# A change to a kernel

A Trainium2 kernel in raw Bass. Each change is traced through the code before it is run; then its result is given, and at the end why.

## The inputs

From the reference program:

~~~python
kernel_name = 'mk_adaln_d1_jaxref_r2_3463e7'
_drawn_inputs = setup_inputs
def setup_inputs(seed: int=0):
    np.random.seed(seed)
    _w = jnp.asarray
    def _L0_attn_setup():
        import jax, jax.numpy as jnp
        import numpy as np
        D_MODEL = 512
        N_HEAD = 16
        SEG = 128
        HEAD_DIM = D_MODEL // N_HEAD
        SCALE = 1.0 / HEAD_DIM ** 0.5
        key = jax.random.key(seed)
        ks = jax.random.split(key, 9)
        B, L, D = (4, 2048, D_MODEL)
        s = 1.0 / np.sqrt(D)
        x = jax.random.normal(ks[0], (B, L, D), dtype=jnp.float32)
        Wq = jax.random.uniform(ks[1], (D, D), jnp.float32, -s, s)
        bq = jax.random.uniform(ks[2], (D,), jnp.float32, -s, s)
        Wk = jax.random.uniform(ks[3], (D, D), jnp.float32, -s, s)
        bk = jax.random.uniform(ks[4], (D,), jnp.float32, -s, s)
        Wv = jax.random.uniform(ks[5], (D, D), jnp.float32, -s, s)
        bv = jax.random.uniform(ks[6], (D,), jnp.float32, -s, s)
        Wo = jax.random.uniform(ks[7], (D, D), jnp.float32, -s, s)
        bo = jax.random.uniform(ks[8], (D,), jnp.float32, -s, s)
        return {'x': x, 'Wq': Wq, 'bq': bq, 'Wk': Wk, 'bk': bk, 'Wv': Wv, 'bv': bv, 'Wo': Wo, 'bo': bo}
    _L0_attn_in = _L0_attn_setup()
    def _L0_ffn_setup():
        import jax, jax.numpy as jnp
        import numpy as np
        B, S, D, H, E = (8, 1024, 512, 2048, 16)
        key = jax.random.key(seed)
        ks = jax.random.split(key, 4)
        sd = 1.0 / np.sqrt(D).astype(np.float32)
        sh = 1.0 / np.sqrt(H).astype(np.float32)
        return {'x': jax.random.normal(ks[0], (B, S, D), jnp.float32), 'Wg': jax.random.normal(ks[1], (D, E), jnp.float32) * sd, 'bg': jnp.zeros((E,), jnp.float32), 'W1': jax.random.normal(ks[2], (E, D, H), jnp.float32) * sd, 'b1': jnp.zeros((E, H), jnp.float32), 'W2': jax.random.normal(ks[3], (E, H, D), jnp.float32) * sh, 'b2': jnp.zeros((E, D), jnp.float32)}
    _L0_ffn_in = _L0_ffn_setup()
    _L0_c = _w((lambda *s: np.random.randn(*s).astype(np.float32) * 0.05)(4, 512))
    _L0_wmod = _w((lambda *s: np.random.randn(*s).astype(np.float32) * 0.05)(512, 6 * 512) * 512 ** (-0.5))
    _d = {'L0_attn_x': _L0_attn_in['x'], 'L0_attn_Wq': _L0_attn_in['Wq'], 'L0_attn_bq': _L0_attn_in['bq'], 'L0_attn_Wk': _L0_attn_in['Wk'], 'L0_attn_bk': _L0_attn_in['bk'], 'L0_attn_Wv': _L0_attn_in['Wv'], 'L0_attn_bv': _L0_attn_in['bv'], 'L0_attn_Wo': _L0_attn_in['Wo'], 'L0_attn_bo': _L0_attn_in['bo'], 'L0_ffn_Wg': _L0_ffn_in['Wg'], 'L0_ffn_bg': _L0_ffn_in['bg'], 'L0_ffn_W1': _L0_ffn_in['W1'], 'L0_ffn_b1': _L0_ffn_in['b1'], 'L0_ffn_W2': _L0_ffn_in['W2'], 'L0_ffn_b2': _L0_ffn_in['b2'], 'L0_c': _L0_c, 'L0_wmod': _L0_wmod}
    _x0 = _d['L0_attn_x']
    _d['L0_attn_x'] = jax.random.normal(jax.random.fold_in(jax.random.key(seed), 1), (4, 2048, 512), dtype=_x0.dtype)
    del _x0
    return _d
def setup_inputs(seed=0):
    import zlib
    import numpy as np
    out = dict(_drawn_inputs(seed))
    spreads = {'L0_ffn_bg': (0.0, 0.466), 'L0_ffn_b1': (0.0, 0.8), 'L0_ffn_b2': (0.0, 0.8)}
    factors = {'L0_attn_bq': 25.503, 'L0_attn_bk': 64.0, 'L0_attn_bv': 6.748, 'L0_attn_bo': 7.74}
    for name, (base, spread) in spreads.items():
        noise = np.random.default_rng([zlib.crc32(name.encode()), seed]).standard_normal(out[name].shape)
        drawn = base * np.exp(spread * noise) if base else spread * noise
        out[name] = jnp.asarray(drawn.astype(out[name].dtype))
    for name, factor in factors.items():
        out[name] = (out[name] * factor).astype(out[name].dtype)
    return out
~~~

## The kernel

This version passes the check below. Parts that the changes do not touch are left out, as marked.

~~~python
from contextlib import ExitStack
import concourse.bass as bass
from concourse import mybir
F32 = mybir.dt.float32
F32R = mybir.dt.float32r
BF16 = mybir.dt.bfloat16
I32 = mybir.dt.int32
ACT = mybir.ActivationFunctionType
ALU = mybir.AluOpType
AX_X = mybir.AxisListType.X
P = 128
GS = 4
ROWS = GS * P
# ... lines 14 to 20 left out
SA, CA, GA, SB, CB, GB, VC = range(7)
class Group:
    def __init__(self, half, par):
        self.half, self.par, self.n = half, par, half * 2 + par
    def plus(self, k):
        q = self.par + k
        return Group(self.half + q // 2, q % 2)
def build_block(nc, x, wq, bq, wk, bk, wv, bv, wo, bo, wg, bg, w1, b1, w2, b2, cond, wmod, out):
    NBATCH, L, D = x.shape
    T = NBATCH * L
    KC = D // P
    NG = T // ROWS
    GPB = L // ROWS
    NSEG = T // P
    E = wg.shape[1]
    H = w1.shape[2]
    CAP = -(-T // E)
    HB = 512
    NB = H // HB
    HC = HB // P
# ... lines 41 to 43 left out
    mod_dram = nc.dram_tensor("mod_rows", (NBATCH, 7, D), F32, kind="Internal").ap()
    qc_dram = nc.dram_tensor("query_consts", (NBATCH, 1), F32, kind="Internal").ap()
# ... lines 46 to 48 left out
    KB = 1024
# ... lines 50 to 52 left out
    cursor = [base]
# ... lines 54 to 59 left out
    def keep(name, shape, dt):
        t, end = at(name, shape, dt, cursor[0])
        cursor[0] = end + (-end) % 32
        return t
# ... lines 64 to 68 left out
    def over(start, *tensors):
        made = []
        for name, shape, dt in tensors:
            t, start = at(name, shape, dt, start)
            made.append(t)
        return made
    ident = keep("ident", [P, P], F32)
# ... lines 76 to 80 left out
    b1_col = keep("b1_col", [P, E * H // P], F32)
# ... lines 82 to 84 left out
    mod_col = keep("mod_col", [P, 2, KC, NBATCH], F32)
    u_col = keep("u_col", [P, KC], F32)
    bias_col = keep("bias_col", [P, 3 * KC], F32)
# ... lines 88 to 97 left out
    (LG_MX, V_MIN, RANK, OVER, SLOT_A, SLOT_B, TILE, LG_SUM, MX, MXC, NEGB, PSUMS, PREC, VE1, MN1, RS1, NR1,
     VE2, MN2, RS2, NR2, QC, QCS, QRAW) = (per_tok[:, i, :] for i in range(24))
    stats = [keep(f"stats{i}", [P, GS, 6], F32) for i in range(2)]
# ... lines 101 to 107 stand in the diff
    q_const_g = keep("q_const_g", [NSEG, 1], F32)
    one_row = keep("one_row", [1, NSEG], F32)
    tok_h = keep("tok_h", [P, GS], I32)
# ... lines 111 to 113 left out
    r_m, r_v, r_xa, r_ht, r_split, r_xr = (region(16) for _ in range(6))
    r_gt, r_u, r_h2, r_h2t, r_p = region(8), region(16), region(16), region(8), region(6)
    r_tab, r_raw0 = region(32), region(8)
    full = [P, KC, D]
    m_hi, m_lo = over(r_m, ("m_hi", full, F32R), ("m_lo", full, F32R))
    v_hi, v_lo = over(r_v, ("v_hi", full, F32R), ("v_lo", full, F32R))
    xa = over(r_xa, ("xa0", full, F32), ("xa1", full, F32))
    ht = over(r_ht, ("ht0", full, F32), ("ht1", full, F32))
    ht_hi, ht_lo = over(r_split, ("ht_hi", full, F32R), ("ht_lo", full, F32R))
    xr = over(r_xr, ("xr0", full, F32), ("xr1", full, F32))
    gt, = over(r_gt, ("gt", full, F32))
# ... lines 125 to 128 left out
    prob, pt_hi, pt_lo = over(r_p, ("prob", seg_sq, F32), ("pt_hi", seg_sq, F32R), ("pt_lo", seg_sq, F32R))
    batch_rows = [P, NBATCH, D]
# ... lines 131 to 150 stand in the diff
        + over(r_ht, ("raw3", full, F32))
    w1_hi, w1_lo, w2_hi, w2_lo = [None] * 2, [None] * 2, [None] * 2, [None] * 2
    w1_hi[0], w1_lo[0] = over(r_m, ("w1_hi0", full, F32R), ("w1_lo0", full, F32R))
# ... lines 154 to 169 left out
    banks = [stack.enter_context(nc.psum_tensor(f"bank{i}", [P, 512], F32)) for i in range(8)]
    big, (s_bank, pt_bank, lg_bank, pos_bank) = banks[:4], banks[4:]
    y_bank, h_bank = banks[:4], banks[4:]
    def sem(name):
        return stack.enter_context(nc.semaphore(name))
# ... lines 175 to 188 stand in the diff
    gsum_stats, gsum_rstd, gsum_xn, gsum_step = (sem(f"gsum_{k}") for k in ("stats", "rstd", "xn", "step"))
    gsum_masked, gsum_negb, gsum_exp, gsum_prob = (sem(f"gsum_{k}") for k in ("masked", "negb", "exp", "prob"))
# ... lines 191 to 195 left out
    t1_full, ht_full, ht_hi_done, ht_split, qc_raw, qc_ready = (sem(k) for k in (
        "t1_full", "ht_full", "ht_hi_done", "ht_split", "qc_raw", "qc_ready"))
    gt_full, gt_done, u_full, u_hi_done, u_split = (sem(k) for k in (
# ... lines 199 to 223 left out
    sp_passed, act_passed, dve_passed, pool_passed = (sem(f"{k}_passed") for k in ("sp", "act", "dve", "pool"))
    def wait_past(eng, s, n):
        if not isinstance(n, int) or n > 0:
            eng.wait_ge(s, n)
    def stand_alone(eng, passed):
        eng.sem_inc(passed, 1)
    def chunk(k):
        return slice(k * P, (k + 1) * P)
    def batch_of(g):
        return g.n // GPB
    def split3(pe, o, a_hi, a_lo, b_hi, b_lo, start, stop):
# ... lines 235 to 242 stand in the diff
    def results_done(eng, e, b):
        if b == 0:
# ... lines 245 to 251 left out
    def _(sp):
        def w_rows(w):
            return w.rearrange("(c p) n -> p c n", p=P)
        def group_rows(rows, g):
# ... lines 256 to 272 stand in the diff
            sp.dma_start(bqk[:, i, :], b.rearrange("(a d) -> a d", a=1).to_broadcast([NBATCH, D])).then_inc(bqk_in, 16)
        sp.dma_start(wo_s[:], w_rows(wo)).then_inc(wo_in, 16)
        sp.dma_start(wv_s[:], w_rows(wv)).then_inc(wv_in, 16)
        sp.dma_start(g_x[:], x_rows.rearrange("(n p) d -> n p d", p=P)[:, 0, :]).then_inc(summ_in, 16)
        sp.dma_start(bo_row[:], bo.rearrange("(a d) -> a d", a=1)).then_inc(bo_in, 16)
        sp.dma_start(bg_bc[:], bg.rearrange("(a d) -> a d", a=1).to_broadcast([P, E])).then_inc(bg_in, 16)
        sp.dma_start(b1_rows[:], b1.rearrange("e (c p) -> (e c) p", p=P).rearrange("(t r) p -> r t p", r=P)) \
            .then_inc(b1_in, 16)
# ... lines 281 to 292 stand in the diff
            seg = slice(b * (NSEG // NBATCH), (b + 1) * (NSEG // NBATCH))
            sp.dma_start(g_b[seg, :], mod_dram[b:b + 1, VC, :].to_broadcast([NSEG // NBATCH, D])).then_inc(vcg_in, 16)
# ... lines 295 to 304 stand in the diff
        sp.wait_ge(table_cleared, 16)
        sp.dma_start(sb_tab[:], spread(SB, P)).then_inc(late_tab_in, 16)
        def iteration(i, cur, prev, load2):
# ... lines 308 to 353 left out
        for par in range(2):
# ... lines 355 to 374 left out
        for par in range(2):
# ... lines 376 to 379 left out
    def _(pe):
# ... lines 381 to 443 stand in the diff
            pe.wait_ge(xn_done, 4 * g.n + 4)
            for k in range(KC):
                if not first:
                    pe.wait_ge(u_split, 4 * g.n - 4 + k + 1)
# ... lines 448 to 498 stand in the diff
                    pe.wait_ge(ht_split, 4 * g.n + k + 1)
# ... lines 500 to 505 stand in the diff
            pe.matmul(pos_bank[:, 0:GS * E], tri[:], flat, start=True, stop=False)
            pe.matmul(pos_bank[:, 0:GS * E].rearrange("p (s e) -> p s e", e=E), ones[:],
                      count[:].unsqueeze(1).to_broadcast([P, GS, E]), start=False, stop=False)
            for s in range(GS - 1):
                last = pe.matmul(pos_bank[:, (s + 1) * E:GS * E].rearrange("p (s e) -> p s e", e=E), ones[:],
                                 onehot[:, s:s + 1, :].to_broadcast([P, GS - 1 - s, E]),
                                 start=False, stop=(s == GS - 2))
            last.then_inc(pos_full, 1)
# ... lines 514 to 520 stand in the diff
                ranks(i.plus(-3))
            if prev2:
# ... lines 523 to 525 left out
                for k in range(KC):
                    if cur and k >= 2:
                        pe.wait_ge(gt_done, 4 * n + k - 1)
                    for s in range(GS):
                        last = pe.transpose(big[(k + 2) % 4][:, chunk(s)], h2[p2.par][:, s, chunk(k)], ident[:])
# ... lines 531 to 537 stand in the diff
            if prev:
                pe.wait_ge(prob_ready, p1.n + 1)
# ... lines 540 to 546 stand in the diff
            if prev:
# ... lines 548 to 552 left out
                for s in range(GS):
                    if cur:
                        pe.wait_ge(gt_done, 4 * n + s + 1)
# ... lines 556 to 568 left out
            if prev2:
                pe.wait_ge(h2t_done, 4 * p2.n + 4)
                wait_past(pe, route, RT * p2.n - RT + 1)
                for s in range(GS):
                    for k in range(KC):
                        last = pe.matmul(lg_bank[:, chunk(s)], h2t[:, k, chunk(s)], wg_pad[:, k, :],
                                         start=(k == 0), stop=(k == KC - 1))
                last.then_inc(lg_full, 1)
# ... lines 577 to 582 stand in the diff
                        last = pe.matmul(s_bank[:, chunk(s)], gt[:, k, chunk(s)], ht[i.par][:, k, chunk(s)],
# ... lines 584 to 599 left out
        def filled_tiles(rows, tile, passed_over=lambda: None, between=lambda: None):
# ... lines 601 to 616 left out
        def hidden(e, b, rows):
            n = NB * e + b
            pe.wait_ge(w1_split, n + 1)
            def product(slots):
                for j in range(HC):
                    if b > 0:
                        pe.wait_ge(relu_done, 4 * n + j - 3)
                    for k in range(KC):
                        if b == 0 and j == 0:
                            pe.wait_ge(bt_split, 4 * e + k + 1)
                        last = split3(pe, h_bank[j][:, 0:slots], w1_hi[b % 2][:, k, chunk(j)],
# ... lines 628 to 640 stand in the diff
            pe.wait_ge(w2_split, n + 1)
# ... lines 642 to 656 left out
        def expert(e, first, last):
            rows = rows_of(e)
# ... lines 659 to 677 left out
    def _(act):
        def copy_out(q, dst, src, scale=1.0):
            act.wait_ge(pro_full, q + 1)
# ... lines 681 to 705 stand in the diff
                act.wait_ge(pro_evac, MCOL + 1)
# ... lines 707 to 742 stand in the diff
            def normalise2(s):
                act.activation(h2[p1.par][:, s, :], xr[p1.par][:, s, :], ACT.Identity, bias=NR2[:, s:s + 1],
                               scale=RS2[:, s:s + 1]).then_inc(xn2_done, 1)
# ... lines 746 to 750 left out
            if prev3:
# ... lines 752 to 771 stand in the diff
            if prev:
# ... lines 773 to 798 left out
        def relu(e, b, j):
# ... lines 800 to 805 left out
            bias = b1_col[:, bass.ds(e * (H // P) + b * HC + j, 1)]
# ... lines 807 to 837 left out
    def _(dve):
# ... lines 839 to 854 left out
        def layer_stats(g, rows, step, ready, per_step, st, mvt, ve, mn, used, parts=P, segs=GS):
            used()
            for s in range(segs):
                dve.bn_stats(st[0:parts, s, :], rows[:, s, :]).then_inc(step, 1)
            dve.wait_ge(step, per_step * g + segs)
            stand_alone(dve, dve_passed)
            for s in range(segs):
                dve.bn_aggr(mvt[0:parts, s, :], st[0:parts, s, :]).then_inc(step, 1)
            dve.wait_ge(step, per_step * g + 2 * segs)
            dve.tensor_scalar(ve[0:parts, 0:segs], mvt[0:parts, 0:segs, 1], EPS, None, ALU.add).then_inc(ready, 1)
            dve.tensor_scalar(mn[0:parts, 0:segs], mvt[0:parts, 0:segs, 0], -1.0, None, ALU.mult).then_inc(ready, 1)
        def stats1(g):
            dve.wait_ge(x_in[g.par], 16 * (g.half + 1))
            layer_stats(g.n, xa[g.par], ln1_step, ln1_ready, 8, stats[0], mv[0], VE1, MN1,
                        lambda: wait_past(dve, xn_done, 4 * g.n))
# ... lines 870 to 880 stand in the diff
            ins.then_inc(fix_step, 1)
            dve.wait_ge(fix_step, fix[0])
        dve.wait_ge(pro_evac, V4 + 1)
# ... lines 884 to 905 stand in the diff
                                 accum_out=q_const[0:NSEG, 3:4]).then_inc(gsum_step, 1)
        dve.wait_ge(gsum_step, 3)
# ... lines 908 to 925 stand in the diff
        dve.scalar_tensor_tensor(out=MXC[0:NSEG, 0:1], in0=MX[0:NSEG, 0:1], scalar=SCALE, in1=q_const[0:NSEG, 3:4],
                                 op0=ALU.mult, op1=ALU.add).then_inc(gsum_step, 1)
        dve.wait_ge(gsum_step, 6)
        dve.tensor_tensor(NEGB[0:NSEG, 0:1], q_const[0:NSEG, 3:4], MXC[0:NSEG, 0:1], ALU.subtract).then_inc(gsum_negb, 1)
        dve.wait_ge(gsum_exp, 1)
# ... lines 931 to 936 stand in the diff
        dve.tensor_tensor(g_x[:], g_a[:], g_split[:, 0, :], ALU.subtract).then_inc(gsum_step, 1)
        dve.wait_ge(gsum_step, 9)
# ... lines 939 to 944 stand in the diff
        dve.wait_ge(bg_in, 16)
        dve.wait_ge(made, POOL_MADE)
        def query_const(g):
            b = batch_of(g)
            for s in range(GS):
                if s > 0:
                    dve.wait_ge(qc_raw, 4 * g.n + s)
                dve.scalar_tensor_tensor(out=qc_junk, in0=xa[g.par][:, s, :], scalar=1.0,
                                         in1=vc_tab[:, bass.ds(b, 1), :].rearrange("p b d -> p (b d)"), op0=ALU.mult,
                                         op1=ALU.mult, accum_out=QRAW[:, s:s + 1]).then_inc(qc_raw, 1)
# ... lines 955 to 1194 left out
        def inverse_root(g, ready, step, ve, mn, rs, nr, parts=P, segs=GS):
# ... lines 1196 to 1261 left out
        def gather(rows, source, tokens, done, n=T):
# ... lines 1263 to 1291 left out
        for par in range(2):
# ... lines 1293 to 1310 left out
def kernel(**inputs):
# ... lines 1312 to 1317 left out
    for name in _INS:
        a = _np.ascontiguousarray(inputs[name])
        arrays[f"in_{name}_dram"] = a
        args.append(nc.dram_tensor(f"in_{name}_dram", a.shape, _mybir.dt.from_np(a.dtype), kind="ExternalInput").ap())
# ... lines 1322 to 1326 left out
~~~

## The check

Each version is built for the chip and then run in the instruction-level simulator with its race detector on. The run must end, and the outputs must be finite and agree with the reference within bounds. A version can fail by a data race, a semaphore race, a deadlock, NaN or inf, wrong values, a read of memory that it has not written, or a refusal by the build. The simulator fills memory that was never written with NaN and refuses most reads of bytes that still belong to an earlier tile.

## Change 1, to the kernel above

~~~diff
--- before.py
+++ after.py
@@ -101,7 +101,6 @@
     mv = [keep(f"mv{i}", [P, GS, 2], F32) for i in range(2)]
     slot_i = [keep(f"slot_i{i}", [P, GS], I32) for i in range(2)]
     pay = [keep(f"pay{i}", [P, GS, 2], I32) for i in range(2)]
-    bias_rows = keep("bias_rows", [3 * KC, P], F32)
     sc_t = keep("sc_t", [P, KC, NBATCH], F32)
     bk_cols = keep("bk_cols", [P, KC, NBATCH], F32)
     q_const = keep("q_const", [P, 4], F32)
@@ -131,20 +130,24 @@
     ga_tab, cb_tab, sb_tab, vc_tab = over(r_tab, *((f"{k}_tab", batch_rows, F32) for k in ("ga", "cb", "sb", "vc")))
     wq_s, wk_s = over(r_xr, ("wq_s", full, F32), ("wk_s", full, F32))
     wv_s, wo_s = over(r_u, ("wv_s", full, F32), ("wo_s", full, F32))
-    m_f, = over(r_gt, ("m_f", full, F32))
+    m_f = over(cursor[0], *((f"m_f{c}", [P, D], F32) for c in range(KC - 1)))
     wo_t, = over(r_h2t, ("wo_t", full, F32))
     vo_f, = over(r_raw0, ("vo_f", full, F32))
-    wm_s = over(r_xa + 8 * KB, ("wm_s0", full, F32)) + over(r_ht + 8 * KB, ("wm_s1", full, F32))
+    wm_a, = over(r_xa + 8 * KB, ("wm_a", full, F32))
+    wm_b, = over(r_ht + 8 * KB, ("wm_b", full, F32))
+    wm_c, wm_d = over(r_xr, ("wm_c", full, F32), ("wm_d", full, F32))
+    wm_s = [wm_a, wm_b, wm_d, wm_c, wm_b, wm_d]
     modr, sc_rows = over(r_h2, ("modr", [NBATCH, 7, D], F32), ("sc_rows", [NBATCH, D], F32))
     g_x, g_a, g_b = over(r_p, ("g_x", [NSEG, D], F32), ("g_a", [NSEG, D], F32), ("g_b", [NSEG, D], F32))
     b1_rows, bo_row, bqk, hg_t = over(r_tab, ("b1_rows", [P, 2, P], F32), ("bo_row", [1, D], F32),
                                       ("bqk", [NBATCH, 2, D], F32), ("hg_t", [P, KC, NSEG], F32))
     g_split, brow, u_row, gg_t = over(r_tab + 8 * KB, ("g_split", [NSEG, 3, D], BF16), ("brow", [1, D], F32),
                                       ("u_row", [1, D], F32), ("gg_t", [P, KC, NSEG], F32))
-    sg, pg, pg_t, table_init = over(r_tab + 16 * KB, ("sg", [NSEG, NSEG], F32), ("pg", [NSEG, P], F32),
-                                    ("pg_t", [NSEG, NSEG], F32), ("table_init", [P, E * CAP // P, 2], I32))
-    sc_tmp, = over(r_raw0, ("sc_tmp", [NBATCH, D], F32))
-    g_c, = over(r_split, ("g_c", [NSEG, D], F32))
+    sg, pg, pg_t, table_init, sc_tmp, bias_rows, g_c, m_f3 = over(r_tab + 16 * KB, ("sg", [NSEG, NSEG], F32), ("pg", [NSEG, P], F32),
+                                    ("pg_t", [NSEG, NSEG], F32), ("table_init", [P, E * CAP // P, 2], I32),
+        ("sc_tmp", [NBATCH, D], F32), ("bias_rows", [3 * KC, P], F32),
+        ("g_c", [NSEG, D], F32), ("m_f3", [P, D], F32))
+    m_f.append(m_f3)
     qc_junk = prob[:].rearrange("p s t -> p (s t)")
     QCS2 = [QC, QCS]
     raw = over(r_raw0, ("raw0", full, F32)) + over(r_xa, ("raw1", full, F32), ("raw2", full, F32)) \
@@ -175,14 +178,15 @@
     made = sem("made")
     ident_made = sem("ident_made")
     init_made = sem("init_made")
-    cond_in, bias_in, wq_in, wk_in, wv_in, wo_in, summ_in = (sem(f"{k}_in") for k in (
-        "cond", "bias", "wq", "wk", "wv", "wo", "summ"))
-    wm_in = [sem(f"wm_in{i}") for i in range(2)]
+    cond_in, bias_in, wv_in, wo_in, summ_in = (sem(f"{k}_in") for k in ("cond", "bias", "wv", "wo", "summ"))
+    wqk_in = [sem(f"wqk_in{k}") for k in range(KC)]
+    wm_in = [sem(f"wm_in{i}") for i in range(6)]
     wg_in, bg_in, bo_in, bqk_in, b1_in = (sem(f"{k}_in") for k in ("wg", "bg", "bo", "bqk", "b1"))
     pro_full, pro_evac = sem("pro_full"), sem("pro_evac")
     sc_step, sc_exp, sc_ready = sem("sc_step"), sem("sc_exp"), sem("sc_ready")
     m_step, v_step, m_split, v_split = sem("m_step"), sem("v_step"), sem("m_split"), sem("v_split")
-    fix_step, mod_fixed, mod_stored = sem("fix_step"), sem("mod_fixed"), sem("mod_stored")
+    fix_step, mod_fixed = sem("fix_step"), sem("mod_fixed")
+    vc_stored, mod_stored = sem("vc_stored"), sem("mod_stored")
     brow_ready = sem("brow_ready")
     vcg_in, qcg_in = sem("vcg_in"), sem("qcg_in")
     tab_in, qc_in, late_tab_in = sem("tab_in"), sem("qc_in"), sem("late_tab_in")
@@ -235,8 +239,11 @@
         pe.matmul(o, a_hi, b_hi, start=start, stop=False)
         pe.matmul(o, a_hi, b_lo, start=False, stop=False)
         return pe.matmul(o, a_lo, b_hi, start=False, stop=stop)
-    (SCT, BCOL, MCH, UROW, V4, UCOL, MODS, MCOL, WOT, VCH, BROW, HGT, GROW, GGT, SG, UG, PGT, TG, B1T,
-     PRO_END) = (0, 1, 2, 6, 7, 8, 9, 15, 16, 20, 24, 25, 26, 27, 28, 29, 30, 31, 32, 33)
+    (MCH, SCT, BCOL, UROW, V4, UCOL, WOT, MCOL, VCH, HGT, GROW, GGT, SG, UG, BROW, PGT, TG, B1T,
+     PRO_END) = (0, 4, 5, 6, 7, 8, 11, 15, 16, 21, 22, 23, 25, 26, 27, 28, 30, 31, 33)
+    MODS = (9, 10, 20, 24, 29, 32)
+    def pro_bank(q):
+        return banks[q % 8 if q < MODS[GA] else 4 + q % 4]
     LAST_POOL_SEG = GS - 1
     POOL_MADE = 9
     DVE_MADE = 9
@@ -256,17 +263,16 @@
             return rows[bass.ds(g.n * ROWS, ROWS), :].rearrange("(s p) d -> p s d", p=P)
         def load_x(g):
             sp.dma_start(xa[g.par][:], group_rows(x_rows, g)).then_inc(x_in[g.par], 16)
+        for k in range(KC):
+            sp.dma_start(wk_s[:, k, :], wk[chunk(k), :]).then_inc(wqk_in[k], 16)
+            sp.dma_start(wq_s[:, k, :], wq[chunk(k), :]).then_inc(wqk_in[k], 16)
         sp.dma_start(sc_rows[:], cond).then_inc(cond_in, 16)
         for i, b in enumerate((bq, bk, bv)):
             sp.dma_start(bias_rows[KC * i:KC * (i + 1), :], b.rearrange("(c p) -> c p", p=P)).then_inc(bias_in, 16)
-        sp.dma_start(wk_s[:], w_rows(wk)).then_inc(wk_in, 16)
-        sp.dma_start(wq_s[:], w_rows(wq)).then_inc(wq_in, 16)
         load_x(Group(0, 0))
         def load_wmod(m):
-            if m >= 2:
-                sp.wait_ge(pro_full, MODS + m - 1)
-            sp.dma_start(wm_s[m % 2][:], wmod[:, m * D:(m + 1) * D].rearrange("(c p) n -> p c n", p=P)) \
-                .then_inc(wm_in[m % 2], 16)
+            sp.dma_start(wm_s[m][:], wmod[:, m * D:(m + 1) * D].rearrange("(c p) n -> p c n", p=P)) \
+                .then_inc(wm_in[m], 16)
         load_wmod(0)
         load_wmod(1)
         for i, b in enumerate((bq, bk)):
@@ -281,12 +287,18 @@
         sp.wait_ge(init_made, 6)
         sp.dma_start(wg_pad[:, :, 0:E], wg.rearrange("(c p) e -> p c e", p=P)).then_inc(wg_in, 16)
         sp.dma_start(table_dram.rearrange("(p a) c -> p a c", p=P), table_init[:]).then_inc(table_cleared, 16)
-        for m in range(2, 6):
-            load_wmod(m)
+        sp.wait_ge(pro_full, UROW + 1)
+        load_wmod(GA)
+        sp.wait_ge(pro_full, V4 + 1)
+        load_wmod(SB)
+        sp.wait_ge(pro_full, MODS[SA] + 1)
+        load_x(Group(0, 1))
+        sp.wait_ge(pro_full, MODS[CA] + 1)
+        load_wmod(CB)
         sp.wait_ge(mod_fixed, 1)
-        sp.dma_start(mod_dram, modr[:]).then_inc(mod_stored, 16)
-        sp.dma_start(qc_dram, q_const[0:NBATCH, 0:1]).then_inc(mod_stored, 16)
-        sp.wait_ge(mod_stored, 32)
+        sp.dma_start(mod_dram[:, VC, :], modr[:, VC, :]).then_inc(vc_stored, 16)
+        sp.dma_start(qc_dram, q_const[0:NBATCH, 0:1]).then_inc(vc_stored, 16)
+        sp.wait_ge(vc_stored, 32)
         def spread(row, n):
             return mod_dram[:, row, :].unsqueeze(0).to_broadcast([n, NBATCH, D])
         for b in range(NBATCH):
@@ -295,10 +307,14 @@
             sp.dma_start(q_const_g[seg, :], qc_dram[b:b + 1, :].to_broadcast([NSEG // NBATCH, 1])).then_inc(qcg_in, 16)
         sp.dma_start(vc_tab[:], spread(VC, P)).then_inc(tab_in, 16)
         sp.dma_start(qc_bc[:], qc_dram.rearrange("b a -> a b").to_broadcast([P, NBATCH])).then_inc(qc_in, 16)
+        sp.wait_ge(pro_full, MODS[GA] + 1)
+        load_wmod(GB)
         sp.wait_ge(g_split_done, 1)
         sp.dma_start(global_dram.rearrange("(n t) d -> n t d", t=3), g_split[:]).then_inc(g_stored, 16)
+        sp.wait_ge(mod_fixed, 2)
+        sp.dma_start(mod_dram[:, 0:VC, :], modr[:, 0:VC, :]).then_inc(mod_stored, 16)
+        sp.wait_ge(mod_stored, 16)
         sp.wait_ge(pro_evac, PRO_END)
-        load_x(Group(0, 1))
         sp.dma_start(ga_tab[:], spread(GA, P)).then_inc(late_tab_in, 16)
         sp.wait_ge(g_stored, 16)
         sp.dma_start(cb_tab[:], spread(CB, P)).then_inc(late_tab_in, 16)
@@ -381,63 +397,65 @@
         def product(q, last):
             last.then_inc(pro_full, 1)
         def bank_free(q):
-            wait_past(pe, pro_evac, q - 7)
+            wait_past(pe, pro_evac, q - 7 if q < MODS[GA] else q - 3)
+        for k in range(KC):
+            pe.wait_ge(wqk_in[k], 32)
+            for c in range(KC):
+                last = pe.matmul(pro_bank(MCH + c)[:, :], wq_s[:, k, chunk(c)], wk_s[:, k, :],
+                                 start=(k == 0), stop=(k == KC - 1))
+                if k == KC - 1:
+                    product(MCH + c, last)
         pe.wait_ge(ident_made, 2)
         pe.wait_ge(sc_ready, 1)
         for k in range(KC):
-            last = pe.transpose(banks[SCT % 8][:, k * NBATCH:(k + 1) * NBATCH], sc_rows[:, chunk(k)],
+            last = pe.transpose(pro_bank(SCT)[:, k * NBATCH:(k + 1) * NBATCH], sc_rows[:, chunk(k)],
                                 ident[0:NBATCH, 0:NBATCH])
         product(SCT, last)
         pe.wait_ge(bias_in, 48)
-        product(BCOL, pe.transpose(banks[BCOL % 8][:, 0:3 * KC], bias_rows[:], ident[0:3 * KC, 0:3 * KC]))
-        pe.wait_ge(wk_in, 16)
-        pe.wait_ge(wq_in, 16)
-        for c in range(KC):
-            for k in range(KC):
-                last = pe.matmul(banks[(MCH + c) % 8][:, :], wq_s[:, k, chunk(c)], wk_s[:, k, :],
-                                 start=(k == 0), stop=(k == KC - 1))
-            product(MCH + c, last)
+        product(BCOL, pe.transpose(pro_bank(BCOL)[:, 0:3 * KC], bias_rows[:], ident[0:3 * KC, 0:3 * KC]))
         pe.wait_ge(pro_evac, BCOL + 1)
         for k in range(KC):
-            last = pe.matmul(banks[UROW % 8][0:1, :], bias_col[:, k:k + 1], wk_s[:, k, :],
+            last = pe.matmul(pro_bank(UROW)[0:1, :], bias_col[:, k:k + 1], wk_s[:, k, :],
                              start=(k == 0), stop=(k == KC - 1))
         product(UROW, last)
         for k in range(KC):
-            last = pe.matmul(banks[V4 % 8][0:NBATCH, :], bk_cols[:, k, :], wq_s[:, k, :],
+            last = pe.matmul(pro_bank(V4)[0:NBATCH, :], bk_cols[:, k, :], wq_s[:, k, :],
                              start=(k == 0), stop=(k == KC - 1))
         product(V4, last)
         pe.wait_ge(pro_evac, UROW + 1)
         bank_free(UCOL)
         for k in range(KC):
-            last = pe.transpose(banks[UCOL % 8][:, k:k + 1], u_row[:, chunk(k)], ident[0:1, 0:1])
+            last = pe.transpose(pro_bank(UCOL)[:, k:k + 1], u_row[:, chunk(k)], ident[0:1, 0:1])
         product(UCOL, last)
-        for m in range(6):
-            bank_free(MODS + m)
-            pe.wait_ge(wm_in[m % 2], 16 * (m // 2 + 1))
+        def modulation(m):
+            bank_free(MODS[m])
+            pe.wait_ge(wm_in[m], 16)
             for k in range(KC):
-                last = pe.matmul(banks[(MODS + m) % 8][0:NBATCH, :], sc_t[:, k, :], wm_s[m % 2][:, k, :],
+                last = pe.matmul(pro_bank(MODS[m])[0:NBATCH, :], sc_t[:, k, :], wm_s[m][:, k, :],
                                  start=(k == 0), stop=(k == KC - 1))
-            product(MODS + m, last)
+            product(MODS[m], last)
+        modulation(SA)
+        modulation(CA)
+        pe.wait_ge(wo_in, 16)
+        for c in range(KC):
+            bank_free(WOT + c)
+            for k in range(KC):
+                last = pe.transpose(pro_bank(WOT + c)[:, chunk(k)], wo_s[:, k, chunk(c)], ident[:])
+            product(WOT + c, last)
         pe.wait_ge(mod_fixed, 1)
         bank_free(MCOL)
         for i, row in enumerate((SA, CA)):
             for k in range(KC):
                 at_col = (i * KC + k) * NBATCH
-                last = pe.transpose(banks[MCOL % 8][:, at_col:at_col + NBATCH], modr[:, row, chunk(k)],
+                last = pe.transpose(pro_bank(MCOL)[:, at_col:at_col + NBATCH], modr[:, row, chunk(k)],
                                     ident[0:NBATCH, 0:NBATCH])
         product(MCOL, last)
-        pe.wait_ge(wo_in, 16)
-        for c in range(KC):
-            bank_free(WOT + c)
-            for k in range(KC):
-                last = pe.transpose(banks[(WOT + c) % 8][:, chunk(k)], wo_s[:, k, chunk(c)], ident[:])
-            product(WOT + c, last)
         pe.wait_ge(wv_in, 16)
         pe.wait_ge(pro_evac, WOT + KC)
         for c in range(KC):
             bank_free(VCH + c)
             for k in range(KC):
-                last = pe.matmul(banks[(VCH + c) % 8][:, :], wv_s[:, k, chunk(c)], wo_t[:, k, :],
+                last = pe.matmul(pro_bank(VCH + c)[:, :], wv_s[:, k, chunk(c)], wo_t[:, k, :],
                                  start=(k == 0), stop=(k == KC - 1))
             product(VCH + c, last)
         def transpose_xn(g, first):
@@ -448,51 +466,6 @@
                 for s in range(GS):
                     last = pe.transpose(big[k][:, chunk(s)], xa[g.par][:, s, chunk(k)], ident[:])
                 last.then_inc(t1_full, 1)
-        pe.wait_ge(pro_evac, WOT + KC)
-        transpose_xn(Group(0, 0), True)
-        pe.wait_ge(ht_full, KC)
-        for k in range(KC):
-            last = pe.matmul(banks[BROW % 8][0:1, :], bias_col[:, 2 * KC + k:2 * KC + k + 1], wo_t[:, k, :],
-                             start=(k == 0), stop=(k == KC - 1))
-        product(BROW, last)
-        pe.wait_ge(gsum_xn, 1)
-        bank_free(HGT)
-        for k in range(KC):
-            last = pe.transpose(banks[HGT % 8][:, k * NSEG:(k + 1) * NSEG], g_a[:, chunk(k)], ident[0:NSEG, 0:NSEG])
-        product(HGT, last)
-        pe.wait_ge(pro_evac, HGT + 1)
-        for k in range(KC):
-            last = pe.matmul(banks[GROW % 8][0:NSEG, :], hg_t[:, k, :], m_f[:, k, :],
-                             start=(k == 0), stop=(k == KC - 1))
-        product(GROW, last)
-        pe.wait_ge(pro_evac, GROW + 1)
-        for k in range(KC):
-            last = pe.transpose(banks[GGT % 8][:, k * NSEG:(k + 1) * NSEG], g_x[:, chunk(k)], ident[0:NSEG, 0:NSEG])
-        product(GGT, last)
-        pe.wait_ge(pro_evac, GGT + 1)
-        for k in range(KC):
-            last = pe.matmul(banks[SG % 8][0:NSEG, 0:NSEG], gg_t[:, k, :], hg_t[:, k, :],
-                             start=(k == 0), stop=(k == KC - 1))
-        product(SG, last)
-        for k in range(KC):
-            last = pe.matmul(banks[UG % 8][0:NSEG, :], hg_t[:, k, :], vo_f[:, k, :],
-                             start=(k == 0), stop=(k == KC - 1))
-        product(UG, last)
-        pe.wait_ge(gsum_prob, 1)
-        product(PGT, pe.transpose(banks[PGT % 8][:, 0:NSEG], pg[:], ident[0:NSEG, 0:NSEG]))
-        pe.wait_ge(pro_evac, PGT + 1)
-        pe.wait_ge(brow_ready, 1)
-        pe.matmul(banks[TG % 8][0:NSEG, :], pg_t[:], g_b[:], start=True, stop=False)
-        product(TG, pe.matmul(banks[TG % 8][0:NSEG, :], one_row[:], brow[:], start=False, stop=True))
-        pe.wait_ge(b1_in, 16)
-        for t in range(2):
-            last = pe.transpose(banks[B1T % 8][:, chunk(t)], b1_rows[:, t, :], ident[:])
-        product(B1T, last)
-        pe.wait_ge(pro_evac, PRO_END)
-        pe.wait_ge(m_split, KC)
-        pe.wait_ge(v_split, KC)
-        pe.wait_ge(wg_in, 16)
-        pe.wait_ge(made, POOL_MADE)
         def g_tile(g, j):
             for k in range(KC):
                 if j == 0:
@@ -500,6 +473,64 @@
                 last = split3(pe, big[j][:, :], m_hi[:, k, chunk(j)], m_lo[:, k, chunk(j)], ht_hi[:, k, :],
                               ht_lo[:, k, :], k == 0, k == KC - 1)
             last.then_inc(gt_full, 1)
+        pe.wait_ge(pro_evac, VCH + KC)
+        transpose_xn(Group(0, 0), True)
+        modulation(GA)
+        pe.wait_ge(gsum_xn, 1)
+        bank_free(HGT)
+        for k in range(KC):
+            last = pe.transpose(pro_bank(HGT)[:, k * NSEG:(k + 1) * NSEG], g_a[:, chunk(k)], ident[0:NSEG, 0:NSEG])
+        product(HGT, last)
+        pe.wait_ge(m_split, KC)
+        g_tile(Group(0, 0), 0)
+        g_tile(Group(0, 0), 1)
+        pe.wait_ge(pro_evac, HGT + 1)
+        bank_free(GROW)
+        for k in range(KC):
+            last = pe.matmul(pro_bank(GROW)[0:NSEG, :], hg_t[:, k, :], m_f[k][:],
+                             start=(k == 0), stop=(k == KC - 1))
+        product(GROW, last)
+        g_tile(Group(0, 0), 2)
+        pe.wait_ge(pro_evac, GROW + 1)
+        for k in range(KC):
+            last = pe.transpose(pro_bank(GGT)[:, k * NSEG:(k + 1) * NSEG], g_x[:, chunk(k)], ident[0:NSEG, 0:NSEG])
+        product(GGT, last)
+        modulation(SB)
+        pe.wait_ge(pro_evac, GGT + 1)
+        bank_free(SG)
+        for k in range(KC):
+            last = pe.matmul(pro_bank(SG)[0:NSEG, 0:NSEG], gg_t[:, k, :], hg_t[:, k, :],
+                             start=(k == 0), stop=(k == KC - 1))
+        product(SG, last)
+        bank_free(UG)
+        for k in range(KC):
+            last = pe.matmul(pro_bank(UG)[0:NSEG, :], hg_t[:, k, :], vo_f[:, k, :],
+                             start=(k == 0), stop=(k == KC - 1))
+        product(UG, last)
+        bank_free(BROW)
+        for k in range(KC):
+            last = pe.matmul(pro_bank(BROW)[0:1, :], bias_col[:, 2 * KC + k:2 * KC + k + 1], wo_t[:, k, :],
+                             start=(k == 0), stop=(k == KC - 1))
+        product(BROW, last)
+        g_tile(Group(0, 0), 3)
+        pe.wait_ge(gsum_prob, 1)
+        bank_free(PGT)
+        product(PGT, pe.transpose(pro_bank(PGT)[:, 0:NSEG], pg[:], ident[0:NSEG, 0:NSEG]))
+        modulation(CB)
+        pe.wait_ge(brow_ready, 1)
+        pe.wait_ge(pro_evac, PGT + 1)
+        bank_free(TG)
+        pe.matmul(pro_bank(TG)[0:NSEG, :], pg_t[:], g_b[:], start=True, stop=False)
+        product(TG, pe.matmul(pro_bank(TG)[0:NSEG, :], one_row[:], brow[:], start=False, stop=True))
+        pe.wait_ge(b1_in, 16)
+        bank_free(B1T)
+        for t in range(2):
+            last = pe.transpose(pro_bank(B1T)[:, chunk(t)], b1_rows[:, t, :], ident[:])
+        product(B1T, last)
+        modulation(GB)
+        pe.wait_ge(v_split, KC)
+        pe.wait_ge(wg_in, 16)
+        pe.wait_ge(made, POOL_MADE)
         def ranks(g):
             pe.wait_ge(route, RT * g.n + 6)
             flat = onehot[:].rearrange("p s e -> p (s e)")
@@ -514,7 +545,8 @@
         def iteration(i, cur, prev, prev2, nxt, prev3):
             n = i.n
             p1, p2 = i.plus(-1), i.plus(-2)
-            if cur:
+            g_tiles = cur and not (isinstance(n, int) and n == 0)
+            if g_tiles:
                 g_tile(i, 0)
                 g_tile(i, 1)
             if prev3 and not cur:
@@ -531,7 +563,7 @@
                     last.then_inc(h2t_full, 1)
             if prev3 and cur:
                 ranks(i.plus(-3))
-            if cur:
+            if g_tiles:
                 if prev2:
                     pe.wait_ge(h2t_done, 4 * p2.n + 1)
                 g_tile(i, 2)
@@ -540,7 +572,7 @@
                 for s in range(GS):
                     last = pe.transpose(pt_bank[:, chunk(s)], prob[:, s, :], ident[:])
                 last.then_inc(pt_full, 1)
-            if cur:
+            if g_tiles:
                 if prev2:
                     pe.wait_ge(h2t_done, 4 * p2.n + 2)
                 g_tile(i, 3)
@@ -577,6 +609,8 @@
             if nxt:
                 transpose_xn(i.plus(1), False)
             if cur:
+                if not g_tiles:
+                    pe.wait_ge(pro_evac, PRO_END)
                 pe.wait_ge(gt_done, 4 * n + 4)
                 for s in range(GS):
                     for k in range(KC):
@@ -628,13 +662,16 @@
                                       w1_lo[b % 2][:, k, chunk(j)], bt_hi[:, k, 0:slots], bt_lo[:, k, 0:slots],
                                       k == 0, k == KC - 1)
                     last.then_inc(h1_full, 1)
-            with pe.If(rows > 3 * P):
-                product(4 * P)
-            with pe.Else():
-                with pe.If(rows > 2 * P):
-                    product(3 * P)
+            def narrowest(widths):
+                if len(widths) == 1:
+                    product(widths[0])
+                    return
+                middle = (len(widths) + 1) // 2
+                with pe.If(rows > widths[middle - 1]):
+                    narrowest(widths[middle:])
                 with pe.Else():
-                    product(2 * P)
+                    narrowest(widths[:middle])
+            narrowest(range(256, ROWS + 1, 64))
         def results(e, b, rows, between=lambda: None):
             n = NB * e + b
             pe.wait_ge(h1_split, 4 * n + 4)
@@ -681,25 +718,27 @@
             act.activation(dst, src, ACT.Copy, scale=scale).then_inc(pro_evac, 1)
         act.wait_ge(cond_in, 16)
         act.activation(sc_tmp[:], sc_rows[:], ACT.Exp, scale=-1.0).then_inc(sc_exp, 1)
-        copy_out(SCT, sc_t[:].rearrange("p k b -> p (k b)"), banks[SCT % 8][:, 0:KC * NBATCH])
+        for c in range(KC):
+            copy_out(MCH + c, m_f[c][:], pro_bank(MCH + c)[:, :])
+        copy_out(SCT, sc_t[:].rearrange("p k b -> p (k b)"), pro_bank(SCT)[:, 0:KC * NBATCH])
         act.wait_ge(pro_full, BCOL + 1)
-        act.activation(bias_col[:], banks[BCOL % 8][:, 0:3 * KC], ACT.Copy)
-        act.activation(bk_cols[:], banks[BCOL % 8][:, KC:2 * KC].unsqueeze(2).to_broadcast([P, KC, NBATCH]),
+        act.activation(bias_col[:], pro_bank(BCOL)[:, 0:3 * KC], ACT.Copy)
+        act.activation(bk_cols[:], pro_bank(BCOL)[:, KC:2 * KC].unsqueeze(2).to_broadcast([P, KC, NBATCH]),
                        ACT.Copy).then_inc(pro_evac, 1)
+        copy_out(UROW, u_row[:], pro_bank(UROW)[0:1, :])
+        copy_out(V4, modr[:, VC, :], pro_bank(V4)[0:NBATCH, :])
+        copy_out(UCOL, u_col[:], pro_bank(UCOL)[:, 0:KC])
+        def modulation_row(m):
+            copy_out(MODS[m], modr[:, m, :], pro_bank(MODS[m])[0:NBATCH, :])
+        modulation_row(SA)
+        modulation_row(CA)
         for c in range(KC):
-            copy_out(MCH + c, m_f[:, c, :], banks[(MCH + c) % 8][:, :])
-        copy_out(UROW, u_row[:], banks[UROW % 8][0:1, :])
-        copy_out(V4, modr[:, VC, :], banks[V4 % 8][0:NBATCH, :])
-        copy_out(UCOL, u_col[:], banks[UCOL % 8][:, 0:KC])
-        for m in range(6):
-            copy_out(MODS + m, modr[:, m, :], banks[(MODS + m) % 8][0:NBATCH, :])
-        copy_out(MCOL, mod_col[:].rearrange("p i k b -> p (i k b)"), banks[MCOL % 8][:, 0:2 * KC * NBATCH])
-        for c in range(KC):
-            copy_out(WOT + c, wo_t[:, c, :], banks[(WOT + c) % 8][:, :])
+            copy_out(WOT + c, wo_t[:, c, :], pro_bank(WOT + c)[:, :])
         act.wait_ge(gsum_rstd, 2)
         act.activation(g_a[:], g_x[:], ACT.Identity, bias=NR2[0:NSEG, 0:1], scale=RS2[0:NSEG, 0:1]).then_inc(gsum_xn, 1)
+        copy_out(MCOL, mod_col[:].rearrange("p i k b -> p (i k b)"), pro_bank(MCOL)[:, 0:2 * KC * NBATCH])
         for c in range(KC):
-            copy_out(VCH + c, vo_f[:, c, :], banks[(VCH + c) % 8][:, :])
+            copy_out(VCH + c, vo_f[:, c, :], pro_bank(VCH + c)[:, :])
         def modulate(g):
             for k in range(KC):
                 act.wait_ge(t1_full, 4 * g.n + k + 1)
@@ -707,36 +746,45 @@
                 act.activation(ht[g.par][:, k, :], big[k][:, :], ACT.Identity,
                                bias=mod_col[:, 0, k, bass.ds(batch_of(g), 1)],
                                scale=mod_col[:, 1, k, bass.ds(batch_of(g), 1)]).then_inc(ht_full, 1)
+        def add_u(g, j):
+            act.wait_ge(gt_full, 4 * g.n + j + 1)
+            act.activation(gt[:, j, :], big[j][:, :], ACT.Identity, bias=u_col[:, j:j + 1]).then_inc(gt_done, 1)
         modulate(Group(0, 0))
-        copy_out(BROW, brow[:], banks[BROW % 8][0:1, :], scale=2.0)
+        modulation_row(GA)
         act.wait_ge(pro_full, HGT + 1)
         for k in range(KC):
             for b in range(NBATCH):
                 seg = slice(b * (NSEG // NBATCH), (b + 1) * (NSEG // NBATCH))
-                ins = act.activation(hg_t[:, k, seg], banks[HGT % 8][:, k * NSEG + seg.start:k * NSEG + seg.stop],
+                ins = act.activation(hg_t[:, k, seg], pro_bank(HGT)[:, k * NSEG + seg.start:k * NSEG + seg.stop],
                                      ACT.Identity, bias=mod_col[:, 0, k, b:b + 1], scale=mod_col[:, 1, k, b:b + 1])
         ins.then_inc(pro_evac, 1)
-        copy_out(GROW, g_x[:], banks[GROW % 8][0:NSEG, :])
+        add_u(Group(0, 0), 0)
+        add_u(Group(0, 0), 1)
+        copy_out(GROW, g_x[:], pro_bank(GROW)[0:NSEG, :])
+        add_u(Group(0, 0), 2)
         act.wait_ge(pro_full, GGT + 1)
         for k in range(KC):
-            ins = act.activation(gg_t[:, k, :], banks[GGT % 8][:, k * NSEG:(k + 1) * NSEG], ACT.Identity,
+            ins = act.activation(gg_t[:, k, :], pro_bank(GGT)[:, k * NSEG:(k + 1) * NSEG], ACT.Identity,
                                  bias=u_col[:, k:k + 1])
         ins.then_inc(pro_evac, 1)
-        copy_out(SG, sg[:], banks[SG % 8][0:NSEG, 0:NSEG])
+        modulation_row(SB)
+        copy_out(SG, sg[:], pro_bank(SG)[0:NSEG, 0:NSEG])
         act.wait_ge(gsum_step, 4)
-        copy_out(UG, g_b[:], banks[UG % 8][0:NSEG, :])
+        copy_out(UG, g_b[:], pro_bank(UG)[0:NSEG, :])
         act.wait_ge(gsum_negb, 1)
         act.activation(pg[:, 0:NSEG], sg[:], ACT.Exp, bias=NEGB[0:NSEG, 0:1], scale=SCALE,
                        accum_out=PSUMS[0:NSEG, 0:1]).then_inc(gsum_exp, 1)
-        copy_out(PGT, pg_t[:], banks[PGT % 8][0:NSEG, 0:NSEG])
-        copy_out(TG, g_a[:], banks[TG % 8][0:NSEG, :])
-        copy_out(B1T, b1_col[:], banks[B1T % 8][:, 0:2 * P])
+        copy_out(BROW, brow[:], pro_bank(BROW)[0:1, :], scale=2.0)
+        add_u(Group(0, 0), 3)
+        copy_out(PGT, pg_t[:], pro_bank(PGT)[0:NSEG, 0:NSEG])
+        modulation_row(CB)
+        copy_out(TG, g_a[:], pro_bank(TG)[0:NSEG, :])
+        copy_out(B1T, b1_col[:], pro_bank(B1T)[:, 0:2 * P])
+        modulation_row(GB)
         def iteration(i, cur, prev, prev2, nxt, prev3):
             n = i.n
             p1, p2 = i.plus(-1), i.plus(-2)
-            def add_u(j):
-                act.wait_ge(gt_full, 4 * n + j + 1)
-                act.activation(gt[:, j, :], big[j][:, :], ACT.Identity, bias=u_col[:, j:j + 1]).then_inc(gt_done, 1)
+            g_tiles = cur and not (isinstance(n, int) and n == 0)
             def empty_u(s):
                 act.wait_ge(u_full, 4 * n + s + 1)
                 act.activation(u_hi[:, s, :], big[s][:, :], ACT.Copy).then_inc(u_hi_done, 1)
@@ -752,20 +800,21 @@
                 p3 = i.plus(-3)
                 act.wait_ge(route, RT * p3.n + 3)
                 act.activation(lg_e[:], lg_d[:], ACT.Exp).then_inc(route_exp, 1)
-            if cur:
-                add_u(0)
-                add_u(1)
+            if g_tiles:
+                add_u(i, 0)
+                add_u(i, 1)
             if prev2:
                 for k in range(KC):
                     act.wait_ge(h2t_full, 4 * p2.n + k + 1)
                     act.activation(h2t[:, k, :], big[(k + 2) % 4][:, :], ACT.Copy).then_inc(h2t_done, 1)
-            if cur:
-                add_u(2)
+            if g_tiles:
+                add_u(i, 2)
             if prev:
                 act.wait_ge(pt_full, p1.n + 1)
                 act.activation(pt_hi[:].rearrange("p s t -> p (s t)"), pt_bank[:, :], ACT.Copy).then_inc(pt_hi_done, 1)
+            if g_tiles:
+                add_u(i, 3)
             if cur:
-                add_u(3)
                 empty_u(0)
                 empty_u(1)
                 empty_u(2)
@@ -870,11 +919,13 @@
         def split_weights(q, src, hi, lo, done, step):
             for c in range(KC):
                 dve.wait_ge(pro_evac, q + c + 1)
-                dve.tensor_copy(hi[:, c, :], src[:, c, :]).then_inc(step, 1)
+                dve.tensor_copy(hi[:, c, :], src[c]).then_inc(step, 1)
                 dve.wait_ge(step, c + 1)
-                dve.tensor_tensor(lo[:, c, :], src[:, c, :], hi[:, c, :].bitcast(F32), ALU.subtract).then_inc(done, 1)
+                dve.tensor_tensor(lo[:, c, :], src[c], hi[:, c, :].bitcast(F32), ALU.subtract).then_inc(done, 1)
         stats1(Group(0, 0))
-        split_weights(MCH, m_f, m_hi, m_lo, m_split, m_step)
+        split_weights(MCH, [t[:] for t in m_f], m_hi, m_lo, m_split, m_step)
+        dve.wait_ge(summ_in, 16)
+        layer_stats(0, g_x[:].unsqueeze(1), gsum_step, gsum_stats, 0, stats[1], mv[1], VE2, MN2, lambda: None, NSEG, 1)
         fix = [0]
         def link(ins):
             fix[0] += 1
@@ -884,22 +935,29 @@
         dve.wait_ge(bqk_in, 32)
         link(dve.scalar_tensor_tensor(out=sc_tmp[:], in0=bqk[:, 0, :], scalar=1.0, in1=bqk[:, 1, :], op0=ALU.mult,
                                       op1=ALU.mult, accum_out=q_const[0:NBATCH, 1:2]))
-        dve.wait_ge(pro_evac, MODS + 2)
+        dve.wait_ge(pro_evac, MODS[SA] + 1)
         link(dve.scalar_tensor_tensor(out=sc_tmp[:], in0=modr[:, VC, :], scalar=1.0, in1=modr[:, SA, :], op0=ALU.mult,
                                       op1=ALU.mult, accum_out=q_const[0:NBATCH, 2:3]))
         link(dve.tensor_tensor(q_const[0:NBATCH, 0:1], q_const[0:NBATCH, 1:2], q_const[0:NBATCH, 2:3], ALU.add))
+        dve.wait_ge(pro_evac, MODS[CA] + 1)
         link(dve.tensor_scalar(modr[:, CA, :], modr[:, CA, :], 1.0, None, ALU.add))
-        link(dve.tensor_tensor(modr[:, VC, :], modr[:, VC, :], modr[:, CA, :], ALU.mult))
-        for row in (GA, GB):
-            dve.wait_ge(pro_evac, MODS + row + 1)
+        dve.tensor_tensor(modr[:, VC, :], modr[:, VC, :], modr[:, CA, :], ALU.mult).then_inc(mod_fixed, 1)
+        def floor_gate(row):
+            dve.wait_ge(pro_evac, MODS[row] + 1)
             link(dve.tensor_scalar(sc_tmp[:], modr[:, row, :], 0.0, 2.0, ALU.is_ge, ALU.mult))
             link(dve.tensor_scalar(sc_tmp[:], sc_tmp[:], -1.0, None, ALU.add))
             link(dve.tensor_tensor(modr[:, row, :], modr[:, row, :], sc_tmp[:], ALU.mult))
             link(dve.scalar_tensor_tensor(out=modr[:, row, :], in0=modr[:, row, :], scalar=GATE_FLOOR, in1=sc_tmp[:],
                                           op0=ALU.max, op1=ALU.mult))
-        dve.tensor_scalar(modr[:, CB, :], modr[:, CB, :], 1.0, None, ALU.add).then_inc(mod_fixed, 1)
-        dve.wait_ge(summ_in, 16)
-        layer_stats(0, g_x[:].unsqueeze(1), gsum_step, gsum_stats, 0, stats[1], mv[1], VE2, MN2, lambda: None, NSEG, 1)
+        split_weights(VCH, [vo_f[:, c, :] for c in range(KC)], v_hi, v_lo, v_split, v_step)
+        def split_rows(g):
+            for k in range(KC):
+                dve.wait_ge(ht_full, 4 * g.n + k + 1)
+                dve.tensor_copy(ht_hi[:, k, :], ht[g.par][:, k, :]).then_inc(ht_hi_done, 1)
+                dve.wait_ge(ht_hi_done, 4 * g.n + k + 1)
+                dve.tensor_tensor(ht_lo[:, k, :], ht[g.par][:, k, :], ht_hi[:, k, :].bitcast(F32), ALU.subtract) \
+                    .then_inc(ht_split, 1)
+        split_rows(Group(0, 0))
         dve.wait_ge(gsum_xn, 1)
         dve.wait_ge(vcg_in, 16 * NBATCH)
         dve.scalar_tensor_tensor(out=g_c[:], in0=g_a[:], scalar=1.0, in1=g_b[:], op0=ALU.mult, op1=ALU.mult,
@@ -908,18 +966,7 @@
         dve.wait_ge(qcg_in, 16 * NBATCH)
         dve.tensor_scalar(q_const[0:NSEG, 3:4], q_const[0:NSEG, 3:4], q_const_g[:, 0:1], SCALE, ALU.add, ALU.mult) \
             .then_inc(gsum_step, 1)
-        split_weights(VCH, vo_f, v_hi, v_lo, v_split, v_step)
-        def split_rows(g):
-            for k in range(KC):
-                dve.wait_ge(ht_full, 4 * g.n + k + 1)
-                dve.tensor_copy(ht_hi[:, k, :], ht[g.par][:, k, :]).then_inc(ht_hi_done, 1)
-                dve.wait_ge(ht_hi_done, 4 * g.n + k + 1)
-                dve.tensor_tensor(ht_lo[:, k, :], ht[g.par][:, k, :], ht_hi[:, k, :].bitcast(F32), ALU.subtract) \
-                    .then_inc(ht_split, 1)
-        split_rows(Group(0, 0))
-        dve.wait_ge(pro_evac, BROW + 1)
-        dve.wait_ge(bo_in, 16)
-        dve.tensor_tensor(brow[:], brow[:], bo_row[:], ALU.add).then_inc(brow_ready, 1)
+        floor_gate(GA)
         dve.wait_ge(gsum_masked, 2)
         dve.reduce_max(MX[0:NSEG, 0:1], sg[:], AX_X).then_inc(gsum_step, 1)
         dve.wait_ge(gsum_step, 5)
@@ -931,6 +978,11 @@
         dve.reciprocal(PREC[0:NSEG, 0:1], PSUMS[0:NSEG, 0:1]).then_inc(gsum_step, 1)
         dve.wait_ge(gsum_step, 7)
         dve.tensor_scalar(pg[:, 0:NSEG], pg[:, 0:NSEG], PREC[0:NSEG, 0:1], None, ALU.mult).then_inc(gsum_prob, 1)
+        dve.wait_ge(pro_evac, BROW + 1)
+        dve.wait_ge(bo_in, 16)
+        dve.tensor_tensor(brow[:], brow[:], bo_row[:], ALU.add).then_inc(brow_ready, 1)
+        dve.wait_ge(pro_evac, MODS[CB] + 1)
+        link(dve.tensor_scalar(modr[:, CB, :], modr[:, CB, :], 1.0, None, ALU.add))
         dve.wait_ge(pro_evac, TG + 1)
         dve.tensor_copy(g_split[:, 0, :], g_a[:]).then_inc(gsum_step, 1)
         dve.wait_ge(gsum_step, 8)
@@ -939,6 +991,8 @@
         dve.tensor_copy(g_split[:, 1, :], g_x[:]).then_inc(gsum_step, 1)
         dve.wait_ge(gsum_step, 10)
         dve.tensor_tensor(g_split[:, 2, :], g_x[:], g_split[:, 1, :], ALU.subtract).then_inc(g_split_done, 1)
+        floor_gate(GB)
+        dve.sem_inc(mod_fixed, 1)
         dve.wait_ge(pro_evac, PRO_END)
         dve.wait_ge(tab_in, 16)
         dve.wait_ge(qc_in, 16)
~~~

### Trace

1. The diff, in order.
- Layout: `bias_rows` leaves `keep`. `m_f` becomes three tiles at `cursor[0]` plus `m_f3`. `wm_s` becomes six entries over four buffers. `sc_tmp`, `bias_rows`, `g_c` and `m_f3` join `r_tab + 16 * KB`.
- Semaphores: `wqk_in[4]`, `wm_in[6]` and `vc_stored` are new.
- Product numbers are permuted; `MODS` is a tuple; `pro_bank` and `bank_free` change at q=20.
- SP: weight loads by chunk, wmod loads spread out, `load_x(Group(0, 1))` earlier, modr stored in two parts.
- PE: MCH first, modulations scattered, group 0's `g_tile`s in the prologue, the PRO_END wait moved.
- PE `hidden`: widths in steps of 64.
- ACT: evacuations reordered, `add_u` hoisted.
- DVE: `split_weights` takes lists, `floor_gate` is split out, `mod_fixed` counts to 2.

2. Do PE and ACT agree on the product order? PE: MCH 0-3, SCT 4, BCOL 5, UROW 6, V4 7, UCOL 8, SA 9, CA 10, WOT 11-14, MCOL 15, VCH 16-19, GA 20, HGT 21, GROW 22, GGT 23, SB 24, SG 25, UG 26, BROW 27, PGT 28, CB 29, TG 30, B1T 31, GB 32. The ACT list has the same order, with `g_a` between WOT and MCOL and `pg` between UG and BROW, neither of which touches `pro_evac`. PRO_END=33. The counts close.

3. Banks. Below 20 the bank is q%8 and reuse needs evac ≥ q-7: UCOL in bank 0 waits 1, VCH+3=19 in bank 3 needs 12, and `pro_evac, WOT + KC`=15 covers it. From 20 the banks are 4 to 7: 20 in bank 4 follows 12, 22 in bank 6 follows 14, 23 in bank 7 follows 15. `pro_evac, VCH + KC`=20 precedes them all. 24 onward waits q-3, the evacuation of q-4. GGT has no `bank_free` but waits 23.
The four MCH accumulations are open together, but in banks 0-3 separately, so the zero region rule of the Trainium skill's PSUM page is met.

4. Do the hoisted `g_tile`s collide in `big`? `transpose_xn` starts after evac 20, so VCH is out of banks 0-3. `g_tile(…, 0)` waits `ht_split` 1 before writing bank 0; DVE made that after `ht_full` 1, which ACT posts after reading bank 0. By k=3 all four banks are evacuated, so tiles 1 to 3 are free. The side products use banks 4-7. In iteration 0 `s_bank` (bank 4) is preceded by `pe.wait_ge(pro_evac, PRO_END)`. No bank meets two engines.

5. Does `add_u` read `u_col` without a wait on its own write? ACT writes it at UCOL; PE waits evac 20 before its g_tiles; ACT waits `gt_full`. Ordered through PE. `gt` no longer shares bytes with `m_f`.

6. The r_tab block. NSEG=64: sg 256, pg 512, pg_t 256, table_init 64·2·4=512, sc_tmp 2048, bias_rows 512, g_c 2048, m_f3 2048. Sum 8192, exactly the slot of `sb_tab`, so the early `vc_tab` load at +24 KiB is not touched. `sb_tab` is loaded after PRO_END, `mod_fixed` 2 and `table_cleared`. Last users: `sc_tmp` in `floor_gate(GB)` before `mod_fixed` 2; `m_f3` by DVE before `m_split` and by PE before GROW's evacuation; `g_c` before `gsum_step` 4. All precede it.

7. `m_f` at `cursor[0]` adds 6 KiB after the regions, 512 bytes fewer in keeps. The base and many keeps are left out, so the total cannot be formed. Tensors of omitted lines 154-169 cannot be compared either.

8. wmod buffers. GA goes to `wm_d`, the bytes of `wk_s`; its last reader is UROW, and SP waits `UROW + 1`. SB goes to `wm_c`, the bytes of `wq_s`; last reader V4, waited. xa1 replaces `wm_a` after SA. CB reuses `wm_b` after CA; GB reuses `wm_d` after GA. ACT writes ht1 for group 1 after it passed pro_full for GB, which covers CB's read. Each `wm_in` gets one 16; `wqk_in[k]` gets two DMAs and the wait is for the full 32, which the DMA page of the Trainium skill requires.

9. Is there a cycle? DVE: `split_weights(MCH…)`, statistics for `g_x`, V4, SA, CA, then `mod_fixed` 1. PE needs that only for MCOL; V4, SA and CA are earlier. ACT's `gsum_rstd` follows the statistics, which DVE now issues before V4. DVE then waits evac 17-20, `ht_full` 1-4, and `vcg_in`, which SP issues after CA and `mod_fixed` 1. `floor_gate(GA)` waits 21, after which ACT needs nothing from DVE until `gsum_step` 4, already issued. PE's `g_tile` 3 stands before `gsum_prob`; ACT's exp stands before BROW's copy. DVE makes `brow_ready` before waiting CB (30), and PE runs CB before TG. SP loads GB on pro_full 21, before `g_split_done`. `floor_gate(GB)` waits 33. The printed lines form no cycle; the Pool lines are omitted.

10. `mod_fixed`: the first increment rides on the VC multiply, whose input CA was linked. The second is a sequencer increment. Could it fire before the work ends? The Trainium skill's PSUM page warns of exactly that for trailing sequencer instructions. Here `link` waits `fix_step` after each operation, the last of `floor_gate(GB)` included, and the VectorE queue is strict FIFO. It closes.
For the stores, VC and `q_const` column 0 are final at 1. Rows 0 to 5 are final at 2, since DVE waited evac 33 and linked the CB addition. `mod_dram[:, 0:VC, :]` may be in flight with the `vc_tab` read of row VC, but the rows share no bytes.

11. Prologue scratch. ACT overwrites `g_x` at GROW after `gsum_xn` and HGT; `g_b` at UG after `gsum_step` 4; `g_a` at TG after HGT and the `g_c` product. `split_rows` now runs before the `g_c` product, and `g_c` has left `r_split`, so `ht_hi` is not destroyed. In DVE, `gsum_step` still goes 2, 3, 4, 5 in that order.

12. `narrowest(range(256, 513, 64))`: five widths, middle 3, split at rows > 384. The upper pair splits at 448; the lower three at 320, then 256. rows=300 takes 320, rows=500 takes 512: never narrower than rows up to 512. Slots 320-383 of a half-filled tile stay unwritten in that product, yet they hold finite leftovers in banks used earlier, and matmul columns are independent. How padding results are dropped is in omitted lines; slots below `rows` are all computed.

13. Weighing. No printed line gives a race, a cycle or a wrong count. What remains is space behind `cursor[0]` and the omitted relu and Pool lines. The riskiest new access is group 0's `g_tile` writing banks 0-3 during the prologue; `pe.wait_ge(pro_evac, VCH + KC)` and the `ht_split` waits close it. The forecast is a pass.

Verdict before the run: it passes the check (chance of passing: 77 in 100).

### Result

The version passed the check.

## Why change 1 passed

A near version failed with a data race:

~~~text
RaceCondition: Single-core race (core 0)
WRITE(pg_t_147) without proper synchronization with prior op READ(pg_t_147) which is PE instruction #183, but this WRITE is only synchronized with PE instructions through #178.
Prior Instruction I-757 :  PE Matmult wait:S[pro_evac]>=27 out=[dt.float32@bank6_set:[[512, 64], [1, 512]]] in=[dt.float32@g_b_136_set:[[512, 64], [1, 512]], dt.float32@pg_t_147_set:[[64, 64], [1, 64]]] start_tensor_calc=True stop_tensor_calc=False tile_size=(64, 64) tile_position=(0, 0) 
[cut]
~~~

From that version to this one (the hunks that bear on the fault; 8 others are left out):

~~~diff
--- before.py
+++ after.py
@@ -518,4 +519,5 @@
         modulation(CB)
         pe.wait_ge(brow_ready, 1)
+        pe.wait_ge(pro_evac, PGT + 1)
         bank_free(TG)
         pe.matmul(pro_bank(TG)[0:NSEG, :], pg_t[:], g_b[:], start=True, stop=False)
~~~

The easiest place to break is TG on PE, which reads `pg_t` after ACT copies it out of PGT's bank. `pe.wait_ge(pro_evac, PGT + 1)` keeps this right: PGT is 28, so PE waits for 29, the increment on that copy.

The near version lacked that line. Its other waits stop short of 29. `bank_free(TG)` gives 30 - 3 = 27, the `wait:S[pro_evac]>=27` in the message. `brow_ready` gives only evacuation 28 (`BROW + 1`), since ACT copies BROW before `add_u(Group(0, 0), 3)` and PGT. So TG's matmul could read `pg_t` before ACT wrote it.

The message reports the same pair from the other side. The `pg_t` write is ordered only behind PE #178, while the read is #183. That fits PGT's transpose as #178, four `modulation(CB)` matmuls, then TG. The writer is not named, but is very likely ACT's `copy_out(PGT, ...)`, which waits only on `pro_full` 29.

The rule comes from the code and the message: a bank-reuse wait covers the product that held the bank before (for TG, the product four earlier), not the operand just produced. The kernel before this change also had the `PGT + 1` wait. The 8 other near-version hunks are not printed here; the diff marks them as not bearing on the fault.

The trace in hindsight. The forecast was right. Its closest deciding work is step 9's order of PE, ACT and DVE, with step 3's bank waits, but neither tests `pg_t`: no step quotes `pe.wait_ge(pro_evac, PGT + 1)`, the line the near run turns on. Step 3's count (24 onward waits q-3) gives 27 for TG, matching the message, yet it was used for banks only, and step 13 names another access as riskiest. Recounted: 8192 bytes in step 6, the `wm_s` map in step 8, the five widths in step 12. Step 7's total, step 9's Pool part and step 12's finite leftovers rested on left-out lines or a guess. The pass settles those doubts, the last two for the simulator, not for a chip.

To carry over. When prologue products are reordered, check each product's SBUF operands separately: for an operand that an evacuation wrote, a wait must reach that evacuation, not only the one that freed the bank.
